# A change to a kernel

A Trainium2 kernel in raw Bass. Each change is traced through the code before it is run; then its result is given, and at the end why.

## The inputs

From the reference program:

~~~python
kernel_name = 'mk_gnn_resnorm_d2_gnn_r8_c708e9'
~~~

The reference program's inputs, by name, type and shape:

~~~text
x: float32 [12500, 128]
src: int32 [200000]
dst: int32 [200000]
edge_attr3_1x32: float32 [200000, 1, 32]
edge_type_5: int32 [200000]
edge_weight1: float32 [200000, 1]
L0_gnn_w1: float32 [640, 128]
L0_gnn_b1: float32 [640]
L0_gnn_g1: float32 [128]
L0_gnn_be1: float32 [128]
L0_gnn_w2: float32 [640, 128]
L0_gnn_b2: float32 [640]
L0_gnn_g2: float32 [128]
L0_gnn_be2: float32 [128]
L1_gnn_W_in: float32 [128, 128]
L1_gnn_Wf1: float32 [32, 128]
L1_gnn_bf1: float32 [128]
L1_gnn_Wf2: float32 [128, 128]
L1_gnn_bf2: float32 [128]
L1_gnn_Wo1: float32 [128, 128]
L1_gnn_bo1: float32 [128]
L1_gnn_Wo2: float32 [128, 128]
L1_gnn_bo2: float32 [128]
~~~

## The kernel

This version passes the check below. Parts that the changes do not touch are left out, as marked.

~~~python
import numpy as np
import concourse.bass as bass
from concourse import mybir
from contextlib import ExitStack
N, E, D, T, RBF = 12500, 200000, 128, 5, 32
EPS = 1e-5
P = 128
TD = T * D
WINDOW = 128
GROUP_TILES = 4
GROUP_EDGES = GROUP_TILES * P
HALF_TILES = 2 * GROUP_TILES
# ... lines 13 to 43 left out
ROW = D + 16
# ... lines 45 to 75 left out
def gnn_program(nc, dram, out):
# ... lines 77 to 80 left out
    with ctx:
        def sb(name, shape, dt=f32):
            return ctx.enter_context(nc.sbuf_tensor(name, shape, dt))
        def pb(name, shape):
            return ctx.enter_context(nc.psum_tensor(name, shape, f32))
        def sem(name):
            return ctx.enter_context(nc.semaphore(name))
        table = [nc.dram_tensor(f"messages_{i}", (NPAD, TD), f32).ap() for i in range(2)]
        node_rows = nc.dram_tensor("node_rows", (NPAD, D), f32).ap()
        htable = nc.dram_tensor("h_in", (NBUF, D), f32).ap()
# ... lines 91 to 103 left out
        span_bc = sb("span_bc", [P, GROUPS], i32)
        flag_f = sb("flag_f", [P, 1])
        flag_i = sb("flag_i", [P, 1], i32)
        edge_rows = sb("edge_rows", [P, 2 * HALF_TILES * ROW])
        onehot = sb("onehot", [P, 2, HALF_TILES, WINDOW])
        work = sb("work", [P, 10 * WIDE])
        x_onehot = sb("x_onehot", [P, GROUP_TILES, WIDE])
        x_rem = sb("x_rem", [P, GROUP_TILES])
        h_stage = sb("h_stage", [P, 2, P])
        ones_d = sb("ones_d", [P, P])
        iota_f = sb("iota_f", [P, WIDE])
        part_i = sb("part_i", [P, 1], i32)
        part_f = sb("part_f", [P, 1])
        w_types = [sb(f"w_types_{i}", [P, TD]) for i in range(2)]
        b_types = [sb(f"b_types_{i}", [P, TD]) for i in range(2)]
        gamma = [sb(f"gamma_{i}", [P, 1]) for i in range(2)]
        beta = [sb(f"beta_{i}", [P, 1]) for i in range(2)]
        w_in = sb("w_in", [P, D])
# ... lines 122 to 128 stand in the diff
        bias_rows, filter_rows = (sb(name, [3, D], bf16) for name in ("bias_rows", "filter_rows"))
        ones_rows = sb("ones_rows", [3, P], bf16)
        cut_stage = sb("cut_stage", [P, 2, HALF_TILES])
        wo1 = sb("wo1", [P, D])
        bo1 = sb("bo1", [P, 1])
        wo2 = sb("wo2", [P, D])
        src_high = sb("src_high", [P, COLS], bf16)
        earlier = sb("earlier", [P, P], bf16)
        ones_b = sb("ones_b", [P, P], bf16)
        first_place = sb("first_place", [P, PARTS, HOT])
        block_end = sb("block_end", [P, PARTS])
        block_end_i = sb("block_end_i", [P, 1], i32)
        beyond_blocks = sb("beyond_blocks", [P, 1])
        bn_mv = sb("bn_mv", [P, 2])
        bn_scale = sb("bn_scale", [P, 1])
        bn_shift = sb("bn_shift", [P, 1])
        bn_tmp = sb("bn_tmp", [P, 2])
        eps_col = sb("eps_col", [P, 1])
# ... lines 147 to 154 left out
        half_cols = HALF_TILES * D
# ... lines 156 to 175 left out
        abs_z, relu_z, log_z, soft = (stage5[:, a] for a in range(4))
        soft_halves = [stage5[:, 3], stage5[:, 2]]
# ... lines 178 to 218 left out
        ps_b = [banks[:, (4 + i) * WIDE:(5 + i) * WIDE] for i in range(4)]
        ps_z = [ps_a[0][:, j * WIDE:(j + 1) * WIDE] for j in range(2)]
        ps_w = [ps_a[1][:, j * WIDE:(j + 1) * WIDE] for j in range(2)]
        sum_banks = [(ps_b[0], ps_b[1], ps_b[3], ps_a[0][:, WIDE:2 * WIDE]), 2 * (ps_b[3], ps_a[0][:, WIDE:2 * WIDE])]
        ps_sums = [[[bank[:, j * WINDOW:(j + 1) * WINDOW] for j in range(2)] for bank in of_pass] for of_pass in sum_banks]
        lanes = ps_a[2].rearrange("p (j n) -> p j n", j=2)[:, :, 0:HOT]
        ps_extra = ps_b[2]
        ps_node_rows = ps_w
        ps_raw, ps_raw_turned = ps_a[1][:, 0:TD], ps_a[1][:, WIDE + 2 * P:WIDE + 3 * P]
        raw_biased = ps_raw.rearrange("p (t d) -> p t d", t=T)
        ps_raw_sums = [ps_b[2][:, (2 + j) * WINDOW:(3 + j) * WINDOW] for j in range(2)]
        ps_counts = [bank[:, 0:HOT] for bank in ps_b[2:4] + [ps_a[0][:, WIDE:2 * WIDE]]]
        ps_before = [bank[:, 0:HOT] for bank in ps_b[0:2] + [ps_a[0][:, 0:WIDE]]]
        ps_steps = [ps_b[2][:, start:start + n] for start, n in zip(STEP_STARTS[:-1], STEPS_KEPT)] + [ps_b[3][:, 0:STEPS_KEPT[-1]]]
        ps_seg = [ps_b[2][:, 0:P], ps_b[0][:, 0:P], ps_b[1][:, 0:P], ps_w[1][:, 0:P], ps_w[0][:, 0:P]]
        beside_bank = [0, 1, 2, 0]
        ps_h, ps_c = ps_b[0:2], ps_b[2:4]
        ps_mean, ps_hrows, ps_xrows = ps_w[0], ps_w[1], ps_b[2]
# ... lines 237 to 248 stand in the diff
        s_row_ready = [sem(f"rows_ready_{i}") for i in range(2)]
        s_row_out = [sem(f"rows_out_{q}") for q in range(SLOTS)]
        s_clear = sem("acc_cleared")
        s_gather = [[sem(f"gathered_{h}_{j}") for j in range(2)] for h in range(GATHER_SLOTS)]
        s_onehot = [sem(f"onehot_ready_{i}") for i in range(2)]
        s_agg = [sem(f"agg_ready_{i}") for i in range(2)]
        s_acc = [sem(f"acc_done_{i}") for i in range(2)]
        s_xoh = [sem(f"extra_onehot_{i}") for i in range(3)]
        s_xagg = [sem(f"extra_agg_{i}") for i in range(3)]
        s_node_turned, s_node_staged, s_node_out = (sem(n) for n in ("node_rows_turned", "node_rows_staged", "node_rows_out"))
        s_raw_in, s_raw_turned, s_raw_h, s_raw_mm = (sem(n) for n in (
            "raw_rows_in", "raw_turned", "raw_h_ready", "raw_transformed"))
        s_raw_biased, s_raw_picked, s_raw_rows, s_raw_hot, s_raw_agg, s_raw_acc = (sem(n) for n in (
            "raw_biased", "raw_picked", "raw_messages", "raw_onehot", "raw_agg", "raw_added"))
        s_xt_in = sem("x_chunk_in")
        s_y, s_mean, s_yc, s_sq, s_sd, s_rsd = (sem(n) for n in (
            "y_done", "mean_ready", "centred", "squares_summed", "sd_done", "sd_inverted"))
        s_rows, s_x1, s_hrow = sem("rows_turned"), sem("x1_done"), sem("h_rows_ready")
# ... lines 267 to 277 left out
        s_z, s_act, s_soft, s_w, s_msg = (sem(n) for n in (
# ... lines 279 to 291 left out
        SLOT2 = 2
# ... lines 293 to 297 left out
        RANGE_LINKS = 14
# ... lines 299 to 303 left out
        def gathers(p, slot, j, turn):
            missing = 0 if slot < GATHER_SLOTS - 1 else GROUP_TILES - LAST_TILES if j == 0 else GROUP_TILES
            done = (turn + (1 - first_turn(p, slot))) * GROUP_TILES - (missing if isinstance(turn, int) and turn == PAIRS - 1 else 0)
# ... lines 307 to 322 left out
        def _(sp):
# ... lines 324 to 327 left out
            for t, name in ((gamma[0], "g1"), (beta[0], "be1"), (w_types[0], "w1T"), (gamma[1], "g2"),
                            (beta[1], "be2"), (w_types[1], "w2T"), (w_in, "W_in"), (wf2, "Wf2"),
                            (bias, "bo2"), (filter_bias, "bf2"), (wo1, "Wo1"), (bo1, "bo1"), (wo2, "Wo2")):
# ... lines 331 to 333 left out
            sp.dma_start(bf1[:, :], dram["bf1"].rearrange("o d -> d o")).then_inc(s_const_in, 16)
            for t, name, n in ((b_types[0], "b1", TD), (b_types[1], "b2", TD)):
                sp.dma_start(t[:, :], dram[name].broadcast_to([P, n])).then_inc(s_const_in, 16)
            for t, name in ((type_tiles, "etype"), (src_idx[:, :], "src"), (dst_tiles, "dst"), (cutoff[:, :], "cutoff")):
                sp.dma_start(t, dram[name]).then_inc(s_edges_in, 16)
            def store_nodes(n, m, stage):
                blocks = min(4, BLOCKS - 4 * m)
                sp.wait_ge(s_node_staged, n + 1)
                sp.dma_start(node_rows[m * WIDE:m * WIDE + blocks * P, :].rearrange("(b p) n -> p b n", p=P),
                             stage[:, 0:blocks * P].rearrange("p (b n) -> p b n", b=blocks)).then_inc(s_node_out, 16)
            for m in range(CHUNKS):
                store_nodes(m, m, row_stages[m])
            dst_flat = dst_rows.rearrange("(o p) n -> o (p n)", o=1)
            for rnd in range(2):
                def store_messages(n, q):
                    sp.wait_ge(s_row_ready[rnd], n + (1 + SLOT3))
                    sp.dma_start(table[rnd][ds(n * P, P), :], out_rows[:, q, :]).then_inc(s_row_out[q], 16)
                with sp.Fori(0, TRANS_ITERS) as r:
                    for q in range(SLOTS):
                        store_messages(r * SLOTS + q, q)
                for n in range(TRANS_ITERS * SLOTS, BLOCKS):
                    store_messages(n, n % SLOTS)
# ... lines 356 to 362 stand in the diff
                    for m in range(CHUNKS):
                        store_nodes(TURNED + m, m, y_row_stage)
            def load_attributes(h, half):
                sp.dma_start(f_sb[:, h, :], dram["attr"][ds(half * (2 * RBF), 2 * RBF), :]).then_inc(s_f_in[h], 16)
            def load_ends(h, half):
                sp.dma_start(dst_bc[:, h, :], dst_flat[0:1, ds(half * COLS_HALF, COLS_HALF)].broadcast_to([P, COLS_HALF])
                             ).then_inc(s_edge_in[h], 16)
            sp.wait_ge(s_range_out, 64)
            def load_x(m):
                sp.dma_start(x_in, dram["xT"][:, ds(m * WIDE, WIDE)]).then_inc(s_xt_in, 16)
            def store_chunk(m):
                sp.wait_ge(s_hrow, m + (1 + SLOT2))
                sp.dma_start(htable[ds(m * WIDE, WIDE), :].rearrange("(b p) n -> p b n", p=P),
                             h_rows.rearrange("p (b n) -> p b n", b=4)).then_inc(s_hout, 16)
                sp.wait_ge(s_x1, m + (1 + SLOT2))
                sp.dma_start(x1_rows[ds(m * P, P), :], x1_stage).then_inc(s_x1out, 16)
            load_x(0)
            sp.wait_ge(s_y, 1)
            load_x(1)
# ... lines 382 to 487 left out
            for m in range(CHUNKS + STORE_LAG):
                if m + 4 < CHUNKS:
                    sp.wait_ge(s_fy, m + (1 + SLOT2))
# ... lines 491 to 500 left out
        def _(pool):
# ... lines 502 to 523 left out
            pool.wait_ge(s_setup, RANGE_LINKS)
# ... lines 525 to 545 left out
            pool.wait_ge(s_setup, RANGE_LINKS + 2)
# ... lines 547 to 557 left out
            def scatter_rows(r, u):
                for h in range(2):
                    pool.wait_ge(s_tagged, r * 2 + (h + 1))
                    for j in range(2):
                        pool.wait_ge(s_msg, r * 4 + (2 * h + j + 1 + SLOT2))
# ... lines 563 to 571 left out
            def normalise(q):
                for b in range(4):
                    row, cols = q * 4 + b, y_rows[q][:, b * P:(b + 1) * P]
                    last = nc.gpsimd.tensor_scalar(cols, cols, ln_mv[:, row, 0:1], ln_rstd[:, row:row + 1],
                                                   ALU.subtract, ALU.mult)
# ... lines 577 to 587 left out
        def _(act):
# ... lines 589 to 593 left out
            for rnd in range(2):
                feat = buf_x if rnd == 0 else buf_a
                act.wait_ge(s_bn[rnd], N // BN_CHUNK + 1)
                nc.scalar.activation(bn_tmp[:, 0:1], bn_mv[:, 1:2], ACT.Sqrt, bias=eps_col[:, 0:1]).then_inc(s_bn_sd, 1)
                act.wait_ge(s_bn[rnd], N // BN_CHUNK + 5)
                def normalised(n, j):
                    act.wait_ge(s_mm_done[rnd], n + 1)
                    nc.scalar.activation(h_stage[:, j % 2, :], feat[:, ds(n * P, P)], ACT.Relu,
                                         bias=bn_shift[:, 0:1], scale=bn_scale[:, 0:1]).then_inc(s_h_ready[rnd], 1)
# ... lines 603 to 607 left out
                for t in range(RAW_ITERS[rnd] * ITER_TILES):
# ... lines 609 to 612 left out
                    nc.scalar.activation(h_stage[:, t % 2, :], ps_raw_turned, ACT.Relu,
                                         bias=bn_shift[:, 0:1], scale=bn_scale[:, 0:1]).then_inc(s_raw_h, 1)
# ... lines 615 to 621 left out
            def sum_squares(m, squared):
                act.wait_ge(s_rows, m + (1 + SLOT2))
                act.wait_ge(s_sd, m + SLOT2)
                for b in range(4):
                    tile = slice(b * P, (b + 1) * P)
                    nc.scalar.activation(squared[:, tile], ps_xrows[:, tile], ACT.Square,
                                         accum_out=square_sum[:, b:b + 1]).then_inc(s_sq, 1)
                act.wait_ge(s_sq, m * 4 + 4)
                act.wait_ge(s_rsd, m + SLOT2)
            def deviation(m):
                sum_squares(m, squares)
                nc.scalar.activation(sd, square_sum, ACT.Sqrt, scale=1.0 / D, bias=eps_col[:, 0:1]).then_inc(s_sd, 1)
            def last_deviation(m):
                sum_squares(m, soft_halves[1][:, 0, :])
                nc.scalar.activation(sd, square_sum, ACT.Ln, scale=1.0 / D, bias=eps_col[:, 0:1]).then_inc(s_sq, 1)
                act.wait_ge(s_sq, CHUNKS * 4 + 1)
                nc.scalar.activation(sd, sd, ACT.Exp, scale=0.5).then_inc(s_sd, 1)
            for m in turns(act, 0, CHUNKS_IN):
                deviation(m)
            def softplus_magnitudes(k):
                for j in range(2):
# ... lines 643 to 654 stand in the diff
                for h in range(2):
                    k, slot = r * 2 + h, r % 2 * 2 + h
                    act.wait_ge(s_cut, k + 4)
                    if r >= 2:
                        act.wait_ge(s_scat[slot], scattered(r // 2))
                    for j in range(2):
                        act.wait_ge(s_hexp, k * 2 + (j + 1))
                        for t in range(GROUP_TILES):
                            i = j * GROUP_TILES + t
                            last = nc.scalar.activation(msg_halves[slot][:, i, 0:D], ps_h[j][:, t * D:(t + 1) * D], ACT.Copy,
                                                        scale=cut_stage[:, h, i:i + 1])
                        last.then_inc(s_hcopy, 1)
                    softplus_magnitudes(k + 1)
                    softplus_logs(k + 1)
            nc.scalar.add_instruction(mybir.InstLoadActFuncSet(
                name=nc.get_next_instruction_name(), engine=mybir.EngineType.Activation, act_func_set_id=EXP_LN_SET))
            softplus_magnitudes(0)
            softplus_logs(0)
# ... lines 673 to 675 left out
            def out_softplus(m, s):
                act.wait_ge(s_fz, m + (1 + SLOT2))
                act.wait_ge(s_fact, m * 4 + 1)
                nc.scalar.activation(abs_z[:, s, :], ps_z[s], ACT.Abs, bias=bo1[:, 0:1]).then_inc(s_fact, 1)
                act.wait_ge(s_fsoft, m + 1)
                nc.scalar.activation(relu_z[:, s, :], ps_z[s], ACT.Relu, bias=bo1[:, 0:1]).then_inc(s_fact, 1)
                act.wait_ge(s_fact, m * 4 + 2)
                nc.scalar.activation(abs_z[:, s, :], abs_z[:, s, :], ACT.Exp, scale=-1.0).then_inc(s_fact, 1)
                act.wait_ge(s_fact, m * 4 + 4)
                nc.scalar.activation(log_z[:, s, :], abs_z[:, s, :], ACT.Ln, bias=half_col[:, 0:1],
                                     scale=0.5).then_inc(s_fact, 1)
            def inverse_deviation(steps, q, chunks):
# ... lines 688 to 690 left out
                nc.scalar.activation(ln_log[:, rows], ln_mv[:, rows, 1], ACT.Ln, bias=eps_col[:, 0:1]).then_inc(s_ln, 1)
# ... lines 692 to 707 left out
        def _(dve):
# ... lines 709 to 712 left out
            def link(ins):
                nonlocal chain_at
                chain_at += 1
                ins.then_inc(chain_sem, 1)
                dve.wait_ge(chain_sem, chain_at)
            begin_chain(s_setup)
# ... lines 719 to 728 left out
            link(nc.vector.tensor_scalar(limits[:, 0:1], limits[:, 2:3], float(WIDE), float(-WIDE * (CHUNK_ITERS - 1)),
                                         ALU.mult, ALU.add))
            link(nc.vector.tensor_scalar(limits[:, 1:2], limits[:, 2:3], float(N), float((CHUNKS_IN - 1) * WIDE - WINDOW),
                                         ALU.mult, ALU.add))
            link(nc.vector.tensor_scalar(off_f[:, 0, :], range_i[:, 0, :], limits[:, 0:1], float(N), ALU.is_lt, ALU.mult))
            link(nc.vector.tensor_scalar(off_f[:, 1, :], range_i[:, 0, :], limits[:, 1:2], float(N), ALU.is_gt, ALU.mult))
            link(nc.vector.tensor_tensor(off_f[:, 0, :], off_f[:, 0, :], off_f[:, 1, :], ALU.max))
            link(nc.vector.tensor_tensor(range_i[:, 1, :], range_f[:, 1, :], off_f[:, 0, :], ALU.max))
            link(nc.vector.memset(eps_col[:, :], EPS))
            def set_up():
                begin_chain(s_setup, RANGE_LINKS + 1)
                dve.wait_ge(s_edges_in, 64)
                link(nc.vector.scalar_tensor_tensor(out=msg_idx[:, :], in0=src_idx[:, :], scalar=float(T), in1=type_tiles,
                                                    op0=ALU.mult, op1=ALU.add))
                dve.wait_ge(s_range_back, 48)
                link(nc.vector.tensor_tensor(dst_local[:, 0:TILES].rearrange("p (g t) -> p g t", t=GROUP_TILES),
                                             dst_tiles[:, 0:TILES].rearrange("p (g t) -> p g t", t=GROUP_TILES),
                                             base_bc[:, :].unsqueeze(2).broadcast_to([P, GROUPS, GROUP_TILES]),
                                             ALU.subtract))
                link(nc.vector.tensor_scalar(src_split, src_idx[:, :], 7, None, ALU.arith_shift_right))
                link(nc.vector.tensor_copy(src_high[:, :], src_split))
                full, rest = divmod(E, P)
                if rest:
                    link(nc.vector.memset(dst_local[rest:P, full:full + 1], -1.0))
                link(nc.vector.memset(dst_local[:, -(-E // P):COLS], -1.0))
# ... lines 754 to 760 stand in the diff
                link(nc.vector.memset(ones_b[:, :], 1.0))
                link(nc.vector.tensor_scalar(earlier[:, :], iota_f[:, 0:P], part_f[:, 0:1], None, ALU.is_gt))
                link(nc.vector.tensor_scalar(beyond_blocks[:, :], part_f[:, :], float(BLOCKS), float(2 * STEPS),
                                             ALU.is_ge, ALU.mult))
                link(nc.vector.memset(first_place[:, :, :], 0.0))
                link(nc.vector.memset(base_row[0:1, GROUPS:GROUPS + 4], 0))
                link(nc.vector.scalar_tensor_tensor(out=raw_type, in0=src_idx[:, 0:RAW_TILES], scalar=float(-T),
                                                    in1=msg_idx[:, 0:RAW_TILES], op0=ALU.mult, op1=ALU.add))
                for t in range(T):
# ... lines 770 to 777 stand in the diff
                        if i < 2:
                            link(nc.vector.tensor_tensor(rest, rest, parts[0:1, i, :], ALU.subtract))
                return nc.vector.value_load(flag_i[0:1, 0:1], min_val=0, max_val=1)
            def node_stats(rnd, feat, c):
                nc.vector.bn_stats(bn_raw[rnd][:, ds(c, 1), :].rearrange("p o s -> p (o s)"),
                                   feat[:, ds(c * BN_CHUNK, BN_CHUNK)]).then_inc(s_bn[rnd], 1)
            def batch_norm(rnd):
                begin_chain(s_bn[rnd], N // BN_CHUNK)
                dve.wait_ge(s_bn[rnd], N // BN_CHUNK)
                link(nc.vector.bn_aggr(bn_mv[:, :], bn_cols[rnd]))
                dve.wait_ge(s_bn_sd, rnd + 1)
                dve.wait_ge(s_const_in, CONSTANTS * 16)
                link(nc.vector.reciprocal(bn_tmp[:, 1:2], bn_tmp[:, 0:1]))
                link(nc.vector.tensor_tensor(bn_scale[:, :], gamma[rnd][:, :], bn_tmp[:, 1:2], ALU.mult))
                link(nc.vector.tensor_tensor(bn_tmp[:, 1:2], bn_scale[:, :], bn_mv[:, 0:1], ALU.mult))
                link(nc.vector.tensor_tensor(bn_shift[:, :], beta[rnd][:, :], bn_tmp[:, 1:2], ALU.subtract))
                if rnd == 1:
                    keep_counts()
            def message_rows(rnd):
                def add_bias(n, q, stored):
                    dve.wait_ge(s_mm_done[rnd], n + (1 + SLOT2))
                    dve.wait_ge(s_row_out[q], rows_out(rnd, q, stored))
                    nc.vector.tensor_tensor(out_rows[:, q, :], ps_a[q % 3][:, 0:TD], b_types[rnd][:, :],
                                            ALU.add).then_inc(s_row_ready[rnd], 1)
# ... lines 802 to 819 left out
            def count_lanes(k, h, j, i):
                dve.wait_ge(s_hot, k + 1)
                dve.wait_ge(s_count, k * 2 + (j + 1))
                nc.vector.tensor_tensor(lane_counts[:, i, :], lane_counts[:, i, :], high_hot[:, h, j, :], ALU.add
# ... lines 824 to 828 left out
            def pair_lanes(k, h, i):
                dve.wait_ge(s_hot, k + (2 * ITERS + 2))
                dve.wait_ge(s_passed, k + (i + 1))
                nc.vector.tensor_tensor(lanes[:, 1, :], lanes[:, 0, :], high_hot[:, h, 0, :], ALU.add).then_inc(s_paired, 1)
            def pick_places(k, h):
                dve.wait_ge(s_paired, k + 1)
                dve.wait_ge(s_placed, k + SLOT2)
                nc.vector.tensor_tensor(picked, lanes, high_hot[:, h, :, :], ALU.mult).then_inc(s_picked, 1)
            def pass_lanes(k, h):
                dve.wait_ge(s_picked, k + 1)
                nc.vector.tensor_tensor(lanes[:, 0, :], lanes[:, 1, :], high_hot[:, h, 1, :], ALU.add).then_inc(s_passed, 1)
            def add_places(k, h):
                dve.wait_ge(s_picked, k + 1)
                dve.wait_ge(s_placed_out, k + 1)
                nc.vector.tensor_reduce(place_stage[:, h, :].rearrange("p (j t) -> p j t", j=2),
                                        picked.rearrange("p j (t n) -> p j t n", t=GROUP_TILES), AX.X,
                                        ALU.add).then_inc(s_placed, 1)
            def keep_places(it, h, k):
                dve.wait_ge(s_placed, k + (1 + SLOT2))
# ... lines 848 to 856 left out
            def first_places():
                begin_chain(s_first, 2 * PARTS)
                by_tile, by_block = "p (t n) -> p n t", "p (n t) -> p n t"
                for i in range(PARTS):
                    link(nc.vector.tensor_tensor_scan(block_ends, block_counts[i], block_counts[i], 0.0, ALU.add, ALU.max))
                    lane = first_place[:, i, :].rearrange(by_tile, t=GROUP_TILES)
                    link(nc.vector.scalar_tensor_tensor(
                        out=lane, in0=block_ends.rearrange(by_block, t=GROUP_TILES),
                        scalar=float(sum(GROUPS_IN[:i]) * GROUP_EDGES), in1=lane, op0=ALU.add, op1=ALU.add))
                    link(nc.vector.tensor_tensor(lane, lane, block_counts[i].rearrange(by_block, t=GROUP_TILES),
                                                 ALU.subtract))
                    link(nc.vector.tensor_tensor(
                        end_column, block_ends.rearrange("p (n t) -> p t n", t=GROUP_TILES)[:, GROUP_TILES - 1, :],
                        ident[:, 0:HIGH], ALU.mult))
                    end = block_end[:, i:i + 1]
                    link(nc.vector.tensor_reduce(end, end_column, AX.X, ALU.add))
# ... lines 873 to 875 left out
                    link(nc.vector.scalar_tensor_tensor(out=end, in0=end, scalar=1.0, in1=part_f[:, :],
                                                        op0=ALU.add, op1=ALU.add))
                    link(nc.vector.tensor_tensor(end, end, beyond_blocks[:, :], ALU.add))
# ... lines 879 to 883 left out
            def step_table():
                begin_chain(s_table)
                dve.wait_ge(s_steps, PARTS)
                for i, (n, first) in enumerate(zip(STEPS_KEPT, STEP_STARTS)):
                    at, group = window_at[:, first:first + n], step_group[0:1, first:first + n]
                    link(nc.vector.tensor_scalar(at, ps_steps[i], float(P), float(NPAD - P), ALU.mult, ALU.min))
                    link(nc.vector.tensor_copy(step_column[0:1, first:first + n], at[0:1, :]))
                    link(nc.vector.scalar_tensor_tensor(out=group, in0=ps_steps[i][0:1, :], scalar=-1.0,
                                                        in1=iota_f[0:1, 0:n], op0=ALU.mult, op1=ALU.add))
                    link(nc.vector.tensor_scalar(group, group, float(GROUP_EDGES), float((GROUPS_IN[i] - 1) * GROUP_EDGES),
                                                 ALU.mult, ALU.min))
                    if i:
                        link(nc.vector.tensor_scalar(group, group, float(sum(GROUPS_IN[:i]) * GROUP_EDGES), None, ALU.add))
                    if i < PARTS - 1:
                        link(nc.vector.memset(window_at[:, first + STEPS_IN[i]:first + n], FAR))
            def accumulate(p, acc, r, h, j, bases, slot):
# ... lines 900 to 903 left out
                nc.vector.tensor_tensor(at, at, ps_sums[p][slot][j], ALU.add).then_inc(s_acc[p], 1)
            def beyond_window(p, acc, r, h):
                for j in range(2):
# ... lines 907 to 909 left out
                    nc.vector.tensor_tensor(x_rem[:, :], cols,
                                            base_bc[:, ds(g, 1)].broadcast_to([P, GROUP_TILES]), ALU.add)
                    nc.vector.drain()
                    nc.vector.tensor_scalar(x_rem[:, :], x_rem[:, :], 1.0, None, ALU.add)
                    nc.vector.drain()
                    nc.vector.scalar_tensor_tensor(out=x_rem[:, :], in0=cols, scalar=float(WINDOW),
                                                   in1=x_rem[:, :], op0=ALU.is_ge, op1=ALU.mult)
                    nc.vector.drain()
                    nc.vector.tensor_scalar(x_rem[:, :], x_rem[:, :], -1.0, None, ALU.add)
                    with dve.Fori(0, WIDE_STEPS) as b:
# ... lines 920 to 926 left out
                        nc.vector.tensor_scalar(x_rem[:, :], x_rem[:, :], float(-WIDE), None, ALU.add)
                        dve.wait_ge(s_xagg[p], step + 1)
                        at = acc[:, ds(b * WIDE, WIDE)]
                        nc.vector.tensor_tensor(at, at, ps_extra[:, :], ALU.add)
# ... lines 931 to 935 left out
            def y_chunk(m):
                dve.wait_ge(s_xt_in, m * 16 + 16)
                chunk = buf_x[:, ds(m * WIDE, WIDE)]
                nc.vector.scalar_tensor_tensor(out=chunk, in0=x_in, scalar=2.0, in1=chunk, op0=ALU.mult,
                                               op1=ALU.add).then_inc(s_y, 1)
            def centre(m):
                dve.wait_ge(s_mean, m + 1)
                dve.wait_ge(s_rows, m + SLOT2)
                nc.vector.tensor_tensor(centred, buf_x[:, ds(m * WIDE, WIDE)], ps_mean, ALU.subtract).then_inc(s_yc, 1)
            def scale_rows(m):
                dve.wait_ge(s_yc, m + (1 + SLOT2))
                dve.wait_ge(s_sd, m + (1 + SLOT2))
                nc.vector.reciprocal(rstd, sd).then_inc(s_rsd, 1)
                dve.wait_ge(s_rsd, m + (1 + SLOT2))
                dve.wait_ge(s_rows, m + (1 + SLOT2))
                dve.wait_ge(s_hout, m * 16 + 16)
                blocks = "p (b n) -> p b n"
                by_row = rstd.unsqueeze(2).broadcast_to([P, 4, D])
                nc.vector.tensor_tensor(h_rows.rearrange(blocks, b=4), ps_hrows.rearrange(blocks, b=4), by_row,
                                        ALU.mult).then_inc(s_hrow, 1)
                dve.wait_ge(s_x1out, m * 16 + 16)
                nc.vector.tensor_tensor(x1_stage.rearrange(blocks, b=4), ps_xrows.rearrange(blocks, b=4), by_row,
                                        ALU.mult).then_inc(s_x1, 1)
# ... lines 959 to 981 left out
            def bias_raw(p, t):
# ... lines 983 to 986 left out
                nc.vector.tensor_tensor(raw_biased, raw_biased,
                                        b_types[p][:, :].rearrange("p (t d) -> p t d", t=T), ALU.add).then_inc(s_raw_biased, 1)
            def pick_raw(p, t):
# ... lines 990 to 994 left out
                nc.vector.tensor_tensor(raw_picked, raw_biased, mask.unsqueeze(2).broadcast_to([P, T, D]),
                                        ALU.mult).then_inc(s_raw_picked, 1)
            def message_raw(p, t):
                dve.wait_ge(s_raw_picked, RAW_BEFORE[p] + t + 1)
                nc.vector.tensor_reduce(raw_rows[p][:, t, :], raw_picked.rearrange("p t d -> p d t"), AX.X, ALU.add
# ... lines 1000 to 1009 left out
            def accumulate_raw(p, acc, half, added):
# ... lines 1011 to 1016 left out
                for j in range(2):
# ... lines 1018 to 1020 left out
                    nc.vector.tensor_tensor(at, at, ps_raw_sums[j], ALU.add).then_inc(s_raw_acc, 1)
# ... lines 1022 to 1034 left out
            def round_half(p, acc, r, u, h, i, bases, beyond):
# ... lines 1036 to 1060 left out
                closing = isinstance(r, int) and r == ITERS - 1 and h == 1
# ... lines 1062 to 1158 left out
                    (count_beyond, rank_beyond)[p]()
                with dve.Else():
                    (count_round, rank_round)[p]()
            for c in range(N // BN_CHUNK):
                if c % (X_COLS // BN_CHUNK) == 0:
                    dve.wait_ge(s_x_in[c * BN_CHUNK // X_COLS], 16)
                node_stats(0, buf_x, c)
            batch_norm(0)
            message_rows(0)
            flag = set_up()
            for q in range(SLOTS):
                dve.wait_ge(s_row_out[q], rows_out(0, q))
            round_pass(0)
            dve.wait_ge(s_acc[0], GROUPS - 1 - 4 * RAW_ITERS[0] + SUMS)
            node_stats(1, buf_a, CHUNKS_IN)
            batch_norm(1)
            message_rows(1)
            first_places()
# ... lines 1177 to 1185 stand in the diff
                    nc.vector.tensor_tensor(spread[:, h, j * WIDE:(j + 1) * WIDE], dst_bc[:, h, j * WIDE:(j + 1) * WIDE],
                                            ps_part.broadcast_to([P, WIDE]), ALU.is_equal).then_inc(s_spread, 1)
            def stage_cutoff(it, h):
                nc.vector.tensor_copy(cut_stage[:, h, :],
                                      cutoff[:, ds(it * ITER_TILES + h * HALF_TILES, HALF_TILES)]).then_inc(s_cut, 1)
            def spread_beyond(r, h):
                with dve.Fori(0, 2) as j:
                    g = r * 4 + 2 * h + j
                    dst = dst_bc[:, h, ds(j * WIDE, WIDE)]
                    nc.vector.drain()
                    nc.vector.tensor_scalar(x_rem[:, 0:1], base_bc[:, ds(g, 1)], 1.0, None, ALU.add)
                    nc.vector.drain()
                    nc.vector.tensor_scalar(x_onehot[:, 0, :], dst, x_rem[:, 0:1], None, ALU.add)
                    nc.vector.drain()
                    nc.vector.scalar_tensor_tensor(out=x_dst, in0=dst, scalar=float(WINDOW), in1=x_onehot[:, 0, :],
                                                   op0=ALU.is_ge, op1=ALU.mult)
                    nc.vector.drain()
                    nc.vector.tensor_scalar(x_dst, x_dst, -1.0, None, ALU.add)
                    with dve.Fori(0, BLOCKS) as b:
# ... lines 1205 to 1209 left out
                        nc.vector.tensor_scalar(x_dst, x_dst, float(-P), None, ALU.add)
                        dve.wait_ge(s_xagg[2], step + 2)
                    nc.vector.drain()
            def step_onehot(k, q, loaded):
# ... lines 1214 to 1216 left out
                nc.vector.scalar_tensor_tensor(
                    out=step_hot[q % HOT_SLOTS], in0=rows_in[:, q, :, D:D + 1].broadcast_to(shape),
# ... lines 1219 to 1224 left out
            def add_segment(k, q, column, bank):
                dve.wait_ge(s_seg, k + (1 + STEP_SLOTS))
                dve.wait_ge(s_added, k + SLOT2)
                at = buf_x[:, ds(column, P)]
                nc.vector.tensor_tensor(at, at, ps_seg[bank], ALU.add).then_inc(s_added, 1)
            def convolution_step(r, u, uses, beyond, adding=False):
                for h in range(2):
# ... lines 1232 to 1250 left out
                    dve.wait_ge(s_hcopy, k * 2 + SLOT2)
# ... lines 1252 to 1254 left out
                    nc.vector.tensor_copy(messages[:, :, D],
                                          src_idx[:, ds(r * ITER_TILES + h * HALF_TILES, HALF_TILES)]).then_inc(s_tagged, 1)
                    for j in range(2):
                        rows = messages[:, j * GROUP_TILES:(j + 1) * GROUP_TILES, 0:D]
                        dve.wait_ge(s_hcopy, k * 2 + (j + 1 + SLOT2))
                        dve.wait_ge(s_w, k * 2 + (j + 1))
                        nc.vector.tensor_tensor(rows, ps_w[j].rearrange("p (t n) -> p t n", n=D), rows,
                                                ALU.mult).then_inc(s_msg, 1)
# ... lines 1263 to 1276 left out
            for c in (edge_rows, buf_a[:, MSG_COLS:MSG_COLS + 2 * HALF_TILES * ROW]):
                nc.vector.memset(c.rearrange("p (t n) -> p t n", n=ROW)[:, :, D:ROW], 0.0).then_inc(s_cut, 1)
# ... lines 1279 to 1281 left out
            dve.wait_ge(s_placed_out, 2 * ITERS + SLOT2)
# ... lines 1283 to 1323 left out
            def out_soft(m, s):
                dve.wait_ge(s_fact, m * 4 + 5)
                nc.vector.tensor_tensor(soft[:, s, :], log_z[:, s, :], relu_z[:, s, :], ALU.add).then_inc(s_fsoft, 1)
            def add_x1(m, q, loaded, stored):
                dve.wait_ge(s_fo, m + (1 + SLOT2))
                dve.wait_ge(s_x1_in[q % 4], loaded)
                dve.wait_ge(s_fin_out[q], stored)
                nc.vector.tensor_tensor(y_rows[q], ps_w[q % 2], x1_in[:, q % 4, :], ALU.add).then_inc(s_fy, 1)
            def row_statistics(m, q):
                dve.wait_ge(s_fy, m + (1 + SLOT2))
# ... lines 1334 to 1345 left out
            def normalise(m):
                dve.wait_ge(s_ln, m // 2 * 2 + 2)
                for b in range(4):
                    row, cols = m % OUT_SLOTS * 4 + b, y_rows[m % OUT_SLOTS][:, b * P:(b + 1) * P]
                    last = nc.vector.tensor_scalar(cols, cols, ln_mv[:, row, 0:1], ln_rstd[:, row:row + 1],
                                                   ALU.subtract, ALU.mult)
# ... lines 1352 to 1363 left out
        def _(pe):
            for rnd in range(2):
                pe.sem_inc(s_mm_done[rnd], SLOT2)
# ... lines 1367 to 1369 left out
            for s in [s_hout, s_x1out] + s_row_out + s_fin_out:
                pe.sem_inc(s, 16)
            for s in (s_yc, s_sd, s_rsd, s_rows, s_x1, s_hrow, s_soft, s_fsoft, s_msg, s_hcopy,
                      s_fz, s_fo, s_fy, s_added, s_placed, s_placed_out):
                pe.sem_inc(s, SLOT2)
            for s in (s_act, s_fact, s_xagg[2], s_count, s_cut):
                pe.sem_inc(s, 1)
            pe.sem_inc(s_seg, STEP_SLOTS)
            def turn_nodes(n, m, feat):
                blocks = range(4 * m, min(4 * m + 4, BLOCKS))
                if n >= 2:
                    pe.wait_ge(s_node_staged, n - 1)
                for b in blocks:
                    last = nc.tensor.transpose(ps_node_rows[n % 2][:, (b % 4) * P:(b % 4 + 1) * P], feat[:, b * P:(b + 1) * P],
                                               ident[:, :])
                last.then_inc(s_node_turned, 1)
            pe.wait_ge(s_setup, 3)
            for m in range(CHUNKS):
                last_column = min(4 * m * P + WIDE, N) - 1
# ... lines 1389 to 1395 stand in the diff
                    pe.wait_ge(s_row_ready[rnd], n + 1)
                    if rnd == 1 and j in (0, 2):
                        pe.wait_ge(s_first, 2 if j == 0 else 2 * PARTS)
                    nc.tensor.matmul(ps_a[j % 3][:, 0:WIDE], h_stage[:, j % 2, :], w_types[rnd][:, 0:WIDE],
                                     start=True, stop=True)
                    nc.tensor.matmul(ps_a[j % 3][:, WIDE:TD], h_stage[:, j % 2, :], w_types[rnd][:, WIDE:TD],
                                     start=True, stop=True).then_inc(s_mm_done[rnd], 1)
                with pe.Fori(0, TRANS_ITERS) as r:
                    for j in range(SLOTS):
                        transform_block(r * SLOTS + j, j)
                for n in range(TRANS_ITERS * SLOTS, BLOCKS):
                    transform_block(n, n)
            def turn_raw(p, t):
                n = RAW_BEFORE[p] + t
                pe.wait_ge(s_raw_in, 16 * (RAW_BEFORE[p] + RAW_ITERS[p] * ITER_TILES))
                if n:
                    pe.wait_ge(s_raw_h, n)
                    pe.wait_ge(s_raw_picked, n)
                nc.tensor.transpose(ps_raw_turned, raw_rows[p][:, t, :], ident[:, :]).then_inc(s_raw_turned, 1)
# ... lines 1415 to 1448 left out
            def aggregate(p, r2, u, h, beyond, between=None):
                r = r2 * 2 + u
                raw = None if beyond else raw_tile(p, r * 2 + h)
                closing = isinstance(r2, int) and r2 == PAIRS - 1 and 2 * u + h == GATHER_SLOTS - 1
# ... lines 1453 to 1482 left out
            def mean(m):
                pe.wait_ge(s_y, m + 1)
                pe.wait_ge(s_yc, m + SLOT2)
                nc.tensor.matmul(ps_mean, ones_d[:, :], buf_x[:, ds(m * WIDE, WIDE)], start=True, stop=True
                                 ).then_inc(s_mean, 1)
            def rows(m):
                pe.wait_ge(s_yc, m + (1 + SLOT2))
                pe.wait_ge(s_hrow, m + SLOT2)
                pe.wait_ge(s_x1, m + SLOT2)
# ... lines 1492 to 1524 left out
                    pe.wait_ge(s_bn[1], CHUNKS_IN)
                for m in range(0 if beyond else CHUNKS - 1, CHUNKS):
                    turn_nodes(TURNED + m, m, buf_a)
                for i in range(PARTS):
                    nc.tensor.matmul(ps_counts[i], ones_b[:, :], lane_counts[:, i, :], start=True, stop=True)
                    nc.tensor.matmul(ps_before[i], earlier[:, :], lane_counts[:, i, :], start=True, stop=True
                                     ).then_inc(s_closed, 1)
            def rank_beyond():
                raw_beyond(1)
                round_loop(1, RAW_ITERS[1], ITERS, True)
                with pe.Fori(0, CHUNKS_IN) as m:
                    mean(m)
                    rows(m)
            def rank_round():
                round_loop(1, RAW_ITERS[1], CHUNK_ITERS, False)
                for r2 in turns(pe, CHUNK_ITERS // 2, PAIRS):
                    for u in range(2):
                        aggregate(1, r2, u, 0, False, lambda: mean(r2 * 2 + (u - CHUNK_ITERS)))
                        aggregate(1, r2, u, 1, False, lambda: rows(r2 * 2 + (u - CHUNK_ITERS)))
# ... lines 1544 to 1550 stand in the diff
                    if rnd == 0:
                        count_round(True)
                    else:
                        rank_beyond()
                with pe.Else():
                    if rnd == 0:
                        count_round(False)
                    else:
                        rank_round()
# ... lines 1560 to 1566 stand in the diff
                        rows = slice(j * RBF, (j + 1) * RBF)
                        last = nc.tensor.matmul(ps_z[j][:, cols], wf1[rows, :], f_sb[rows, h, cols], start=True, stop=True)
                        if part:
                            last.then_inc(s_z, 1)
            pe.wait_ge(s_placed, 2 * ITERS + SLOT2)
            filter_in(0, 0, 16)
            rows(CHUNKS_IN)
            def sum_segment(k, q, bank, added=None):
                pe.wait_ge(s_step_hot, k + 1)
                if added is not None:
                    pe.wait_ge(s_added, added)
                for t in range(GROUP_TILES):
                    last = nc.tensor.matmul(ps_seg[bank], rows_in[:, q, t, 0:D], step_hot[q % HOT_SLOTS][:, t, :],
                                            start=(t == 0), stop=(t == GROUP_TILES - 1))
                last.then_inc(s_seg, 1)
            def beyond_block(k, j, b):
                step = (k * 2 + j) * BLOCKS + b
                pe.wait_ge(s_xh_in, step * 16 + 16)
                pe.wait_ge(s_xoh[2], step + 1)
# ... lines 1586 to 1589 left out
            def convolution_step(r, beyond, adding):
                for h in range(2):
# ... lines 1592 to 1594 left out
                    for j in range(2):
# ... lines 1596 to 1598 left out
                        if adding:
                            pe.wait_ge(s_added, first + (SLOT2 - 1))
# ... lines 1601 to 1611 left out
                    for j in range(2):
                        pe.wait_ge(s_msg, k * 2 + (j + 1))
                        if isinstance(r, int) and k == 0:
                            pe.wait_ge(s_hrow, CHUNKS + SLOT2)
                        nc.tensor.matmul(ps_w[j], ones_rows[:, :], filter_rows[:, :].unsqueeze(1).broadcast_to([3, 4, D]),
                                         start=True, stop=False)
                        pe.wait_ge(s_soft, k * 2 + (j + 1 + SLOT2))
                        for t in range(GROUP_TILES):
                            tile = slice(t * P, (t + 1) * P)
                            last = nc.tensor.matmul(ps_w[j][:, tile], soft_halves[h][:, j, tile], wf2[:, :],
                                                    start=False, stop=(t == GROUP_TILES - 1))
                        last.then_inc(s_w, 1)
                    if adding:
                        sum_segment(first, 4 * h, beside_bank[0], first + SLOT2)
                        for i in (1, 2):
                            pe.wait_ge(s_hcopy, k * 2 + (i + SLOT2))
                            sum_segment(first + i, 4 * h + i, beside_bank[i])
                        sum_segment(first + 3, 4 * h + 3, beside_bank[3], first + (1 + SLOT2))
# ... lines 1630 to 1645 left out
            pe.wait_ge(s_msg, 4 * ITERS + SLOT2)
# ... lines 1647 to 1651 left out
            pe.wait_ge(s_added, STEPS + SLOT2)
            def out_z(m, s):
                pe.wait_ge(s_fsoft, m + 1)
                nc.tensor.matmul(ps_z[s], wo1[:, :], buf_x[:, ds(m * WIDE, WIDE)], start=True, stop=True).then_inc(s_fz, 1)
            def out_rows_sum(m, s):
                pe.wait_ge(s_fy, m + 1)
                nc.tensor.matmul(ps_w[s], ones_rows[:, :], bias_rows[:, :].unsqueeze(1).broadcast_to([3, 4, D]),
                                 start=True, stop=False)
                pe.wait_ge(s_fsoft, m + (1 + SLOT2))
# ... lines 1661 to 1674 left out
def kernel(**inputs):
# ... lines 1676 to 1693 left out
    for i in (1, 2):
        arrays[f"w{i}T"] = np.ascontiguousarray(np.asarray(inputs[f"L0_gnn_w{i}"]).T)
        arrays[f"b{i}"] = np.asarray(inputs[f"L0_gnn_b{i}"]).reshape(1, TD)
        arrays[f"g{i}"] = np.asarray(inputs[f"L0_gnn_g{i}"]).reshape(D, 1)
        arrays[f"be{i}"] = np.asarray(inputs[f"L0_gnn_be{i}"]).reshape(D, 1)
    for name in ("W_in", "Wf1", "Wf2", "Wo1", "Wo2"):
        arrays[name] = np.asarray(inputs[f"L1_gnn_{name}"])
    for name, shape in (("bf1", (1, D)), ("bo1", (D, 1)), ("bf2", (1, D)), ("bo2", (1, D))):
# ... lines 1702 to 1705 left out
    out = nc.dram_tensor("out", (NBUF, D), mybir.dt.float32, kind="ExternalOutput").ap()
# ... lines 1707 to 1709 left out
~~~

## The check

Each version is built for the chip and then run in the instruction-level simulator with its race detector on. The run must end, and the outputs must be finite and agree with the reference within bounds. A version can fail by a data race, a semaphore race, a deadlock, NaN or inf, wrong values, a read of memory that it has not written, or a refusal by the build. The simulator fills memory that was never written with NaN and refuses most reads of bytes that still belong to an earlier tile.

## Change 1, to the kernel above

~~~diff
--- before.py
+++ after.py
@@ -122,7 +122,6 @@
         ident = sb("ident", [P, P])
         wf1 = sb("wf1", [2 * RBF, D])
         bf1 = sb("bf1", [P, 1])
-        bf1_below = sb("bf1_below", [P, 1])
         wf2 = sb("wf2", [P, D])
         bias, filter_bias = (sb(name, [1, D]) for name in ("bias", "filter_bias"))
         bias_parts, filter_parts = (sb(name, [1, 3, D], bf16) for name in ("bias_parts", "filter_parts"))
@@ -237,12 +236,11 @@
         ps_iota = ps_a[0][:, 0:WINDOW]
         ps_step_iota = ps_b[3][:, WIDE - P:WIDE]
         ps_part = ps_b[3][:, WIDE - P - 1:WIDE - P]
-        ps_bias = ps_b[2][0:1, 0:D]
         s_range_in, s_edges_in, s_const_in = sem("range_in"), sem("edges_in"), sem("const_in")
         s_x_in = [sem(f"x_in_{i}") for i in range(X_PARTS)]
         s_iota, s_setup = sem("iota_made"), sem("setup_step")
         s_range_out, s_range_back = sem("range_and_short_rows_stored"), sem("range_back")
-        s_parts_in, s_bias_split, s_bias_passed = sem("bias_rows_in"), sem("bias_split"), sem("first_bias_through_second_filter")
+        s_parts_in, s_bias_split = sem("bias_rows_in"), sem("bias_split")
         s_bn, s_bn_sd = [sem(f"bn_step_{i}") for i in range(2)], sem("bn_sd")
         s_h_ready = [sem(f"h_ready_{i}") for i in range(2)]
         s_mm_done = [sem(f"transform_done_{i}") for i in range(2)]
@@ -356,7 +354,7 @@
                 for q in range(SLOTS):
                     sp.wait_ge(s_row_out[q], rows_out(rnd, q))
                 if rnd == 0:
-                    sp.wait_ge(s_bias_split, 11)
+                    sp.wait_ge(s_bias_split, 10)
                     for rows, parts in ((bias_rows, bias_parts), (filter_rows, filter_parts)):
                         for i in range(3):
                             sp.dma_start(rows[i:i + 1, :], parts[0:1, i, :]).then_inc(s_parts_in, 16)
@@ -643,12 +641,15 @@
                     act.wait_ge(s_z, k * 2 + (j + 1))
                     act.wait_ge(s_soft, k * 2 + (j + 1))
                     nc.scalar.activation(abs_z[:, j, :], ps_z[j], ACT.Abs, bias=bf1[:, 0:1]).then_inc(s_act, 1)
+                    if k >= 2:
+                        act.wait_ge(s_w, k * 2 + (j - 3))
+                    nc.scalar.activation(soft_halves[k % 2][:, j, :], ps_z[j], ACT.Relu, bias=bf1[:, 0:1]).then_inc(s_act, 1)
             def softplus_logs(k):
                 for j in range(2):
-                    act.wait_ge(s_act, k * 6 + (2 + j))
+                    act.wait_ge(s_act, k * 8 + (2 + 2 * j))
                     nc.scalar.activation(abs_z[:, j, :], abs_z[:, j, :], ACT.Exp, scale=-1.0).then_inc(s_act, 1)
                 for j in range(2):
-                    act.wait_ge(s_act, k * 6 + (4 + j))
+                    act.wait_ge(s_act, k * 8 + (6 + j))
                     nc.scalar.activation(abs_z[:, j, :], abs_z[:, j, :], ACT.Ln, bias=half_col[:, 0:1],
                                          scale=0.5).then_inc(s_act, 1)
             def convolution_step(r):
@@ -754,7 +755,6 @@
                 link(nc.vector.tensor_reduce(flag_f[:, :], span_bc[:, :], AX.X, ALU.max))
                 link(nc.vector.tensor_scalar(flag_i[:, :], flag_f[:, :], float(WINDOW), None, ALU.is_ge))
                 link(nc.vector.memset(half_col[:, :], 0.5))
-                link(nc.vector.tensor_scalar(bf1_below[:, :], bf1[:, :], -1.0, None, ALU.mult))
                 link(nc.vector.memset(zero_col[:, :], 0.0))
                 link(nc.vector.memset(ones_d[:, :], 1.0 / D))
                 link(nc.vector.memset(ones_rows[:, :], 1.0))
@@ -770,8 +770,6 @@
                     for masks, types in zip(raw_masks, (raw_type[:, 0:masks_apart], raw_type[:, masks_apart:RAW_TILES])):
                         link(nc.vector.tensor_scalar(masks[:, :, t], types, float(t), None, ALU.is_equal))
                 begin_chain(s_bias_split)
-                dve.wait_ge(s_bias_passed, 1)
-                link(nc.vector.tensor_tensor(filter_bias[:, :], filter_bias[:, :], ps_bias, ALU.add))
                 for rest, parts in ((bias[:, :], bias_parts), (filter_bias[:, :], filter_parts)):
                     for i in range(3):
                         link(nc.vector.tensor_copy(parts[0:1, i, :], rest))
@@ -1177,9 +1175,8 @@
             round_pass(1)
             def soft_half(k, h):
                 for j in range(2):
-                    dve.wait_ge(s_act, k * 6 + (6 + j))
-                    nc.vector.scalar_tensor_tensor(out=soft_halves[h][:, j, :], in0=ps_z[j], scalar=bf1_below[:, 0:1],
-                                                   in1=abs_z[:, j, :], op0=ALU.max, op1=ALU.add).then_inc(s_soft, 1)
+                    dve.wait_ge(s_act, k * 8 + (8 + j))
+                    nc.vector.tensor_tensor(soft_halves[h][:, j, :], soft_halves[h][:, j, :], abs_z[:, j, :], ALU.add).then_inc(s_soft, 1)
             def spread_half(it, h):
                 dve.wait_ge(s_edge_in[h], it * 16 + 16)
                 for j in range(2):
@@ -1389,7 +1386,6 @@
                 pe.wait_ge(s_x_in[last_column // X_COLS], 16)
                 turn_nodes(m, m, buf_x)
             pe.wait_ge(s_const_in, CONSTANTS * 16)
-            nc.tensor.matmul(ps_bias, bf1[:, :], wf2[:, :], start=True, stop=True).then_inc(s_bias_passed, 1)
             def transform(rnd):
                 def transform_block(n, j):
                     pe.wait_ge(s_h_ready[rnd], n + 1)
@@ -1544,7 +1540,7 @@
             for rnd in range(2):
                 transform(rnd)
                 if rnd == 0:
-                    pe.wait_ge(s_setup, RANGE_LINKS + 30)
+                    pe.wait_ge(s_setup, RANGE_LINKS + 29)
                     pe.wait_ge(s_parts_in, 96)
                     flag = nc.tensor.value_load(flag_i[0:1, 0:1], min_val=0, max_val=1)
                 with pe.If(flag > 0):
@@ -1560,7 +1556,8 @@
             mean(CHUNKS_IN)
             def filter_in(k, h, f_count):
                 pe.wait_ge(s_f_in[h], f_count)
-                pe.wait_ge(s_soft, k * 2 + SLOT2)
+                if not isinstance(k, int) or k:
+                    pe.wait_ge(s_act, k * 8 - 3)
                 for part in range(2):
                     cols = slice(part * WIDE // 2, (part + 1) * WIDE // 2)
                     for j in range(2):
~~~

### Trace

1. Hunks in order.
   - Hunk 1: `bf1_below` (4 bytes per partition) is removed.
   - Hunk 2: the view `ps_bias` in `ps_b[2]` and semaphore `s_bias_passed` go.
   - Hunk 3: the SP wait on `s_bias_split` goes from 11 to 10.
   - Hunk 4: ACT gains a Relu from `ps_z[j]` into `soft_halves[k % 2][:, j, :]`, with a wait on `s_w` for k >= 2. The `s_act` waits go from stride 6 to stride 8.
   - Hunk 5: the `bf1_below` link leaves the `s_setup` chain.
   - Hunk 6: the wait on `s_bias_passed` and the add into `filter_bias` leave the `s_bias_split` chain.
   - Hunk 7: `soft_half` waits `k * 8 + (8 + j)` and adds `abs_z` in place in SBUF.
   - Hunk 8: the PE matmul into `ps_bias` goes.
   - Hunk 9: the PE wait goes from `RANGE_LINKS + 30` to `+ 29`.
   - Hunk 10: `filter_in` waits `s_act >= k * 8 - 3` instead of `s_soft`, and skips the wait for integer k = 0.

2. Is the algebra still the same? Before: `max(z, -b) + log`, which equals `relu(z + b) - b + log`. The missing b was restored by adding `bf1 @ wf2` to `filter_bias`. Now Relu uses `bias=bf1[:, 0:1]`, so `soft` holds `relu(z + b) + log` in full, and `filter_bias` is no longer corrected. Both halves of the compensation leave together. The values agree.

3. Bias chain count. The old links were 1 add plus, for each of two rows, 3 copies and 2 subtracts: 1 + 2 * 5 = 11. The new total is 10, as `sp.wait_ge(s_bias_split, 10)` says. All ten links precede the six DMAs of parts. The chain reads `bias` and `filter_bias`, which SP loads. DVE runs `batch_norm(0)` earlier with `dve.wait_ge(s_const_in, CONSTANTS * 16)`, so the loads have landed without the removed wait.

4. Setup chain count. One `link` on `s_setup` is removed, so the final count falls by one and 29 replaces 30. Pool's `RANGE_LINKS + 2` sits early in the chain, before `half_col`, and does not shift. Waits on `s_setup` in left-out lines are not visible and are not guessed at. `s_bias_passed` has one wait and one increment in the old lines, and both are gone.

5. Does anything lean on the removed PE matmul? It wrote only row 0 of `ps_b[2]`, and only the removed DVE add read it. The PE wait on `s_const_in` before it stays, so `w_types` are loaded before `transform`.

6. `s_act` by hand. PE adds 1 at the start. For one k the ACT order is Abs0, Relu0, Abs1, Relu1, Exp0, Exp1, Ln0, Ln1. The values reached are 8k+2, 8k+3, 8k+4, 8k+5, 8k+6, 8k+7, 8k+8, 8k+9.
   - Exp j waits `k * 8 + (2 + 2 * j)`: 8k+2 and 8k+4, the values of Abs0 and Abs1.
   - Ln j waits `k * 8 + (6 + j)`: Exp0 and Exp1.
   - DVE waits `k * 8 + (8 + j)`: Ln0 and Ln1.
   - k = 0: 2, 4; 6, 7; 8, 9. k = 5: 42, 44; 46, 47; 48, 49. For the last k the same form holds.
   Could ACT pass at k = 0 without PE's 1? `act.wait_ge(s_z, ...)` needs a PE matmul that follows `pe.sem_inc(s, 1)`, so the 1 is in. All other increments come from ACT, whose queue the Trainium skill's PSUM page calls strict FIFO, and each is attached to its engine instruction.

7. `filter_in` overwriting `ps_z`. The readers of `ps_z` for k-1 are now Abs and Relu on ACT only; DVE no longer reads it. The last reader is Relu1 of k-1, value 8(k-1)+5 = 8k-3. That is exactly the new wait: k = 1 waits 5, k = 2 waits 13, k = 10 waits 77. Abs0, Relu0 and Abs1 have lower counts. For k = 0 the old wait was `s_soft >= SLOT2`, met by PE's own increment, so it ordered nothing. `pe.wait_ge(s_placed, 2 * ITERS + SLOT2)` before `filter_in(0, 0, 16)` is unchanged. A bank collision between PE and ACT on `ps_z` is closed by the 8k-3 wait.

8. Relu overwriting `soft_halves[k % 2]`. Its earlier user is k-2: DVE's add and PE's matmul reading `soft_halves[h][:, j, tile]`.
   - The w matmuls of k-2 add to `s_w`, which starts at 0; the j-th gives (k-2)*2 + j + 1 = 2k + j - 3. The code waits `k * 2 + (j - 3)`. For k = 2: 1 and 2. For k = 7: 11 and 12.
   - DVE's k-2 add is covered by `act.wait_ge(s_soft, k * 2 + (j + 1))`, which with the initial 2 means soft j of k-1 is done.
   `k % 2` equals h in `k = r * 2 + h`, as PE and DVE index it. `r` indexes Python lists through `slot` and is tested by `if r >= 2`, so it is an integer on ACT and the list index is legal.

9. DVE's in-place add reads Relu j and Ln j. Ln0 at 8k+8 follows Relu0 at 8k+3; Ln1 at 8k+9 follows Relu1 at 8k+5. Both inputs and the output are SBUF float32 views starting in the same partition, legal for `tensor_tensor`. The ACT Relu form, PSUM in and SBUF out with a [P, 1] bias, is the one `relu_z` uses. Abs_z reuse by Abs of k+1 is held by the same `s_soft` wait.

10. Does the new `s_w` wait close a cycle? ACT in step k runs `softplus_magnitudes(k + 1)` and waits for the w matmuls of k-1. These need `s_msg >= (k-1)*2 + (j+1)`, messages of k-2, and `s_soft` of k-1. The messages of k-2 need ACT copies made in step k-2, and soft k-1 needs Ln of k-1, also issued in ACT step k-2. Both lie behind ACT's position. PE's waits on `s_hcopy` for k are met by copies that ACT issues before `softplus_magnitudes(k + 1)`. `filter_in(k + 1)` now waits for Relu1 of k, which is earlier than the old soft k, so PE is held less. No cycle appears.

11. First write of `soft_halves[0]`, k = 0. The slot is `stage5[:, 3]`, and ACT now writes it earlier than DVE did. Who used those bytes before? The `stage5` definition and chunk staging views (`centred`, `h_rows`, `x1_stage`, `squares`) are left out. PE issues `rows(CHUNKS_IN)` after `filter_in(0, 0, 16)`, so a staging view there in `stage5[:, 3]` would be exposed. The printed lines show no such alias. `last_deviation` uses `soft_halves[1]`, which is `stage5[:, 2]`, disjoint from the k = 0 Relu target. This remains the one open place.

12. First write of `soft_halves[1]`, k = 1. `last_deviation` writes it as scratch on ACT, whose accumulated squares are awaited by `act.wait_ge(s_sq, m * 4 + 4)`. The Relu for k = 1 is on the same in-order engine, in step 0 of the convolution. Where `last_deviation` is called is left out. If it precedes the loop, that wait closes the pair.

13. The tail. `out_z` overwrites `ps_z` after `s_msg >= 4 * ITERS + SLOT2`. The final messages need the final w matmuls, which wait on soft of k = 2 * ITERS - 1 and hence on its Relu; the Relu of the k after it is covered by `pe.wait_ge(s_added, STEPS + SLOT2)` before `out_z(0, 0)`, since DVE's last adds follow the last `soft_half`. `log_z` shares `stage5[:, 2]` with `soft_halves[1]`; its write follows `s_fz`, behind those matmuls on PE.

14. Weighing. Every printed count closes: 10, 29, stride 8, 8k-3 and 2k+j-3. The riskiest new access is the ACT Relu into `soft_halves`, closed for k >= 2 by `act.wait_ge(s_w, k * 2 + (j - 3))`. The residual risk is an unseen alias of `stage5[:, 3]` at k = 0, which would be a data race. The forecast is that the version passes.

Verdict before the run: it passes the check (chance of passing: 85 in 100).

### Result

The version passed the check. It also gave the right result on a Trainium2 chip.

## Why change 1 passed

A near version deadlocked:

~~~text
DeadlockException: Deadlock detected!
simulate(): machine quiescent with 7 timeline(s) still parked — deadlock:
  The program has branches, so an instruction said to be still to come may never run.
  Core 0: PE is stuck at I-71527 (EventSemaphore, just before kernel.py:1545): setup_step (Sem109) is 43 and must be >= 44. Everything found on this core that adds to it has run; DVE I-33940 (TensorScalarPtr, kernel.py:771) is the last in program order.
  Core 0: SP is stuck at I-216 (DMACopy, kernel.py:360): bias_split (Sem113) is 10 and must be >= 11. Everything found on this core that adds to it has run; DVE I-33960 (TensorCopy, kernel.py:775) is the last in program order.
[cut]
~~~

From that version to this one:

~~~diff
--- before.py
+++ after.py
@@ -355,5 +355,5 @@
                     sp.wait_ge(s_row_out[q], rows_out(rnd, q))
                 if rnd == 0:
-                    sp.wait_ge(s_bias_split, 11)
+                    sp.wait_ge(s_bias_split, 10)
                     for rows, parts in ((bias_rows, bias_parts), (filter_rows, filter_parts)):
                         for i in range(3):
@@ -1541,5 +1541,5 @@
                 transform(rnd)
                 if rnd == 0:
-                    pe.wait_ge(s_setup, RANGE_LINKS + 30)
+                    pe.wait_ge(s_setup, RANGE_LINKS + 29)
                     pe.wait_ge(s_parts_in, 96)
                     flag = nc.tensor.value_load(flag_i[0:1, 0:1], min_val=0, max_val=1)
~~~

The change removes one link from each of two DVE chains whose totals other engines wait for. On `s_bias_split` the add of `ps_bias` goes. What is left is two rows of three copies and two subtracts, so 2 * 5 = 10, and SP waits 10. On `s_setup` the `bf1_below` link goes, so the chain ends at 14 + 29 = 43, and PE waits `RANGE_LINKS + 29`.

The near version kept 11 and `+ 30`. Its message says `setup_step (Sem109) is 43 and must be >= 44` and `bias_split (Sem113) is 10 and must be >= 11`, with every found increment already run. The rule is in the message and the code: a wait above the sum of all increments never ends.

The other risk is order, and printed lines hold it:
- The last reader of `ps_z` for k-1 is the second Relu, which brings `s_act` to 8(k-1) + 5. `filter_in` waits `k * 8 - 3`.
- Relu overwrites `soft_halves[k % 2]` only after `act.wait_ge(s_w, k * 2 + (j - 3))`, when PE has read the values of k-2.
- DVE adds after `k * 8 + (8 + j)`, the count of Ln j.

The values stay right because the Relu with `bias=bf1[:, 0:1]` and the dropped `bf1`, `wf2` correction change together. The near message says nothing of these orders.

The trace in hindsight. The forecast was right. Steps 3 and 4 decided it: they recounted 10 and 29, exactly the two numbers the near version lacked. Steps 6 to 8 closed the remaining order, and their recounts hold (8k-3, 2k+j-3, 8k+8+j). 

Step 11 rested on the left-out `stage5` and staging definitions. The pass settles in the simulator that the k = 0 Relu into `stage5[:, 3]` races with nothing there. Step 12 rested on the unseen call of `last_deviation`, and the pass with the race detector on settles that too. The right result on the chip is a separate observation and proves no ordering.

To carry over. When a change removes a linked instruction from a counted semaphore chain, recount the chain's total and lower each wait on its end by the same number. When a second reader of a PSUM bank moves to another engine, recompute which increment marks the last reader.
